# A change to a kernel

A Trainium2 kernel in raw Bass. Each change is traced through the code before it is run; then its result is given, and at the end why.

## The inputs

From the reference program:

~~~python
kernel_name = 'mk_decoder_postln_d1_seqx_r4_2c579a'
~~~

The reference program's inputs, by name, type and shape:

~~~text
x: float32 [8, 512, 256]
ctx_1024: float32 [8, 1024, 256]
L0_attn_Wq: float32 [1024, 256]
L0_attn_Wk: float32 [1024, 256]
L0_attn_Wv: float32 [256, 256]
L0_attn_Wdl: float32 [192, 256]
L0_attn_Wdt: float32 [16, 256]
L0_attn_Wout: float32 [256, 256]
L0_attn_A_log: float32 [16]
L0_attn_dt_bias: float32 [16]
L0_attn_Lp: float32 [16, 12]
L0_attn_ln_g: float32 [256]
L0_attn_ln_b: float32 [256]
L0_xattn_Wq: float32 [256, 256]
L0_xattn_Wk: float32 [256, 256]
L0_xattn_Wv: float32 [256, 256]
L0_xattn_Wo: float32 [256, 256]
L0_xattn_bo: float32 [256]
L0_ffn_gate_w: float32 [32, 256]
L0_ffn_gate_b: float32 [32]
L0_ffn_w1: float32 [32, 257, 1024]
L0_ffn_w2: float32 [32, 1025, 256]
~~~

## The kernel

This version passes the check below. Parts that the changes do not touch are left out, as marked.

~~~python
from contextlib import ExitStack
import numpy as np
import concourse.bass as bass
from concourse import mybir
F32 = mybir.dt.float32
BF16 = mybir.dt.bfloat16
ALU = mybir.AluOpType
ACT = mybir.ActivationFunctionType
AX_X = mybir.AxisListType.X
P = 128
B, T, D = 8, 512, 256
H, S, HD = 16, 64, 16
LV = 12
KV = 1024
# ... lines 15 to 33 left out
def jobs(names):
    return {n: k for k, n in enumerate(names)}
# ... lines 36 to 61 left out
def prologue(nc, sh, dram):
    with ExitStack() as ctx:
# ... lines 64 to 87 left out
        def _(sp):
# ... lines 89 to 101 left out
        def _(pool):
# ... lines 103 to 112 left out
        def _(pe):
# ... lines 114 to 129 left out
        def _(dve):
# ... lines 131 to 158 left out
        def _(act):
# ... lines 160 to 171 left out
        last = nc.vector.bn_aggr(mv[:, g, :], stats[:, g, :])
    return last
SECTIONS = ("pro", "first", "mid", "last", "tail")
class Lane:
    def __init__(self, lists, slots):
# ... lines 177 to 179 left out
        self.per_batch = n["mid"]
        assert self.per_batch % slots == 0
        self.start = {"pro": 0, "first": n["pro"], "mid": n["pro"] + n["first"]}
        self.start["last"] = self.start["mid"] + (B - 2) * n["mid"]
# ... lines 184 to 187 left out
    def count(self, sec, b, name):
        return self.latest(sec, b, (name, 0))
    def latest(self, sec, b, *needs):
        k = self.start[sec] + 1 + max(self.position(sec, name) + added for name, added in needs if name is not None)
        return k + (b - 1) * self.per_batch if sec == "mid" else k
    def position(self, sec, name):
        if name[0] == "before":
            return self.index["mid"][name[1:]] - self.per_batch
        return self.index[sec][name]
def sections(eng, body):
    body("pro", 0)
    body("first", 0)
    with eng.Fori(1, B - 1) as b:
        body("mid", b)
    body("last", B - 1)
    body("tail", B)
def flags(sec):
    return sec not in ("pro", "tail"), sec in ("mid", "last", "tail"), sec in ("first", "mid")
def sa_pair(sec, i, lag):
    now, prev, _ = flags(sec)
    p = i - lag
    return (p if now else None) if p >= 0 else (p + PAIRS if prev else None)
def sa_jobs(section):
    now, prev, nxt = flags(section)
# ... lines 212 to 214 left out
    for i in range(PAIRS if now else 5):
# ... lines 216 to 220 left out
        if i == 2 and nxt:
# ... lines 222 to 235 left out
def self_attention(nc, sh, dram):
    with ExitStack() as ctx:
# ... lines 238 to 279 left out
        act_full, act_evac = sem("sa_act_full"), sem("sa_act_evac")
        dve_full, dve_evac = sem("sa_dve_full"), sem("sa_dve_evac")
# ... lines 282 to 290 left out
        def _(sp):
# ... lines 292 to 300 left out
            def body(sec, b):
                now, prev, nxt = flags(sec)
                if now and nxt:
                    sp.wait_ge(act_full, SA_ACT.count(sec, b, ("qk", 0)))
                    sp.dma_start(xtv[:], x_of(b + 1)).then_inc(xv_loaded, 16)
                    sp.wait_ge(act_full, SA_ACT.count(sec, b, ("qk", PAIRS - 1)))
# ... lines 307 to 310 left out
        def _(pe):
            def body(sec, b):
                now, prev, nxt = flags(sec)
                def before(i, name):
                    return (name, i - 1) if i else ("before", name, PAIRS - 1)
                def take_a(name, after=None):
                    pe.wait_ge(act_evac, SA_ACT.latest(sec, b, (name, 0), (after, ACT_SLOTS)))
                    return psA[:, SA_ACT.slot(sec, name)]
                def take_v(name):
                    pe.wait_ge(dve_evac, SA_DVE.count(sec, b, name))
                    return psV[:, SA_DVE.slot(sec, name)]
                def evacuated_a(name):
                    pe.wait_ge(act_evac, SA_ACT.latest(sec, b, (name, ACT_SLOTS)))
# ... lines 324 to 346 left out
                for i in range(PAIRS if now else 5):
                    p = sa_pair(sec, i, 0)
                    if p is not None:
# ... lines 350 to 352 left out
                        for n, w in enumerate((wq, wk)):
# ... lines 354 to 365 left out
                    if p is not None:
                        out = take_a(("state", i), after=before(i, "ktok"))
                        pe.wait_ge(vp_ready, b * PAIRS + (i - 2 + 1))
                        for g, (s0, n) in enumerate(((0, 8), (4, 4), (8, 4), (12, 3))):
# ... lines 370 to 391 left out
                    if p is not None:
                        out = take_v(("far", i))
                        evacuated_a(("state", i))
                        for g, (s0, n) in enumerate(((0, 3), (3, 4), (7, 4), (11, 5))):
# ... lines 396 to 409 left out
                    if i == 2 and nxt:
# ... lines 411 to 427 left out
        def _(act):
            def body(sec, b):
                now, prev, nxt = flags(sec)
                bn = b + 1 if now else 0
                def full(name):
                    act.wait_ge(act_full, SA_ACT.count(sec, b, name))
                    return psA[:, SA_ACT.slot(sec, name)]
                def evacuate_values():
                    if now:
                        act.wait_ge(v_copied, b + 1)
                    for n in range(2):
                        src = full(("vl", n))
                        nc.scalar.copy(VL[:, 2 * n:2 * n + 2, :], src.rearrange("p (g c) -> p g c", c=BANK)[:, :, 0:NV]
                                       ).then_inc(act_evac, 1)
# ... lines 442 to 459 left out
                if sec == "pro":
                    act.nop().then_inc(act_evac, ACT_SLOTS)
# ... lines 462 to 467 left out
                for i in range(PAIRS):
                    if now:
                        src = full(("qk", i))
# ... lines 471 to 474 left out
                        last.then_inc(act_evac, 1)
                    if i < (PAIRS if now else 6) and sa_pair(sec, i, 2) is not None:
                        src = full(("state", i))[:, 0:512].rearrange("q (s c) -> q s c", c=32)
# ... lines 478 to 481 left out
                        last.then_inc(act_evac, 1)
                    if sa_pair(sec, i, 1) is not None:
                        nc.scalar.copy(Kt[:], full(("ktok", i))[:, 0:T]).then_inc(act_evac, 1)
                    if sa_pair(sec, i, 2) is not None:
                        nc.scalar.copy(nearT[:].rearrange("q h t -> q (h t)"), full(("near", i))[:, 0:2 * P]
                                       ).then_inc(act_evac, 1)
                    if i == 5 and prev:
                        normalise(0)
                    if i == 2 and nxt:
                        evacuate_values()
                    if i == 2 and prev:
                        nc.scalar.copy(YT[:, 1, :], full(("yT", 1))[:, 0:T]).then_inc(act_evac, 1)
                    if i == 3 and nxt:
                        level_exponentials()
                    if i == 4 and nxt:
                        distances()
                    if i == 6 and nxt:
                        decays()
                    if i == 7 and now:
                        nc.scalar.copy(YT[:, 0, :], full(("yT", 0))[:, 0:T]).then_inc(act_evac, 1)
# ... lines 502 to 505 left out
        def _(pool):
# ... lines 507 to 509 left out
            for n, c in enumerate(coefficients):
# ... lines 511 to 517 left out
            def body(sec, b):
                now, prev, nxt = flags(sec)
# ... lines 520 to 524 left out
                def level_logits():
                    pool.wait_ge(act_evac, SA_ACT.count(sec, b, ("vl", 1)) + ACT_SLOTS)
# ... lines 527 to 566 left out
                def decay_factors():
                    decb = sh.dec[:, :, :, bass.ds(b * H, H)]
                    for n, (level, mask) in enumerate(((0, M6A), (0, M6B), (1, M7))):
# ... lines 570 to 574 left out
                def copy_values():
                    if prev:
                        pool.wait_ge(act_full, SA_ACT.count(sec, b, ("near", 1)))
# ... lines 578 to 596 left out
                for i in range(PAIRS):
# ... lines 598 to 605 left out
                    if i == 3 and nxt:
                        level_logits()
                        differences()
                    if i in POLY and nxt:
# ... lines 610 to 612 left out
        def _(dve):
# ... lines 614 to 616 left out
            def body(sec, b):
                now, prev, nxt = flags(sec)
                bn = b + 1 if now else 0
                def full(name):
                    dve.wait_ge(dve_full, SA_DVE.count(sec, b, name))
                    return psV[:, SA_DVE.slot(sec, name)]
# ... lines 623 to 657 left out
                def output_factors():
# ... lines 659 to 662 left out
                    for n, (level, mask) in enumerate(((0, U6A), (0, U6B), (1, U7))):
# ... lines 664 to 668 left out
                if sec == "pro":
                    dve.nop().then_inc(dve_evac, DVE_SLOTS)
# ... lines 671 to 676 left out
                for i in range(PAIRS):
                    p = sa_pair(sec, i, 3)
                    if p is not None:
                        yv = Y[:].rearrange("p g (h c) -> p h g c", c=HD)
                        near = full(("nearT", i))[:, 0:2 * P].rearrange("p (h g c) -> p h g c", h=2, c=BLK)
                        for hh in range(2):
                            last = nc.vector.tensor_tensor(yv[:, 2 * p + hh], yv[:, 2 * p + hh], near[:, hh, :, 0:HD], ALU.add)
                        last.then_inc(dve_evac, 1)
# ... lines 685 to 687 left out
                    if p is not None:
                        nc.vector.tensor_tensor(
                            Wn[:, p % 2], full(("score", i))[:, 0:2 * G * BLK].rearrange("p (g h s) -> p h g s", g=G, h=2),
                            NEAR[:, 2 * p:2 * p + 2], ALU.mult).then_inc(dve_evac, 1)
# ... lines 692 to 698 left out
                    if p is not None:
                        src = full(("far", i))
# ... lines 701 to 704 left out
                        ).then_inc(dve_evac, 1)
                        dve.drain()
                        yp = Y[:, :, 32 * p:32 * p + 32]
                        nc.vector.tensor_reduce(yp, tmp[:, :, 0:3, :].rearrange("p g s c -> p g c s"), AX_X, ALU.add)
# ... lines 709 to 717 left out
                    if i == 2 and nxt:
                        spread_sums()
                    if i in (3, 4) and prev:
                        for g in (2 * i - 6, 2 * i - 5):
                            src = full(("out", g))
                            nc.vector.tensor_tensor(o[:, g, :], src[:, 0:D], xb[:, g, :], ALU.add).then_inc(dve_evac, 1)
# ... lines 724 to 736 left out
                    if i == 7 and nxt:
# ... lines 738 to 748 left out
        names = [f"n{k}" for k in range(len(shape))]
        sizes = {n: v for n, v in zip(names[1:], shape[1:])}
        ap = ap.bitcast(BF16) if dt == BF16 else ap
        return ap if len(shape) == 1 else ap.rearrange(f"p ({' '.join(names)}) -> p {' '.join(names)}", **sizes)
def load_group_weights(sp, sh, dram, which, n, e0):
    dst = sh.w1[n][:] if which == 1 else sh.w2[n][:]
    dst = dst.rearrange("p (e c) -> p e c", e=EG)
    for j in range(EG):
        e = bass.ds(e0 + j, 1)
        if which == 1:
            src = dram["w1"][e, 0:D, :].rearrange("o (p k) n -> p (o k n)", k=KD)
        else:
            src = dram["w2"][e, 0:F, :].rearrange("o (p c) n -> p (o c n)", c=FC)
        sp.dma_start(dst[:, j, :], src).then_inc((sh.w1_loaded if which == 1 else sh.w2_loaded)[n], 16)
QUADS, KT = 4, KV // P
STEPS = QUADS * KT
LEAD = 12
TAIL_STEPS = 20
CA_SCALE = HD ** -0.5
ROWS = 6 * HD
Q_PARTS = (0, 0, 1, 0, 2, 1)
K_PARTS = (0, 1, 0, 2, 0, 1)
def max_step(pos):
    return [("m", pos, k) for k in range(4)], ([("nmT", pos // KT - 1)] if pos % KT == 0 and pos else [])
def ca_jobs(section):
    a, v = [], []
    if section == "pro":
        a = ["x1T", "q", ("k", 0), ("k", 1), ("v", 0)]
        for pos in range(LEAD):
            m, n = max_step(pos)
            v += m + n
        return a, v
# ... lines 781 to 786 stand in the diff
        if prev:
            if s == 2:
                v.append(("otr", 3))
            if s == 4:
                a.append("oT")
            if s in (6, 7):
                v += [("wo", 2 * (s - 6)), ("wo", 2 * (s - 6) + 1)]
            if s == 12:
                a.append("x2T")
            v += {13: ["lg"], 17: ["p8T"], 18: ["mg"], 19: ["mT"]}.get(s, [])
        if now and s % KT == 2 and s > KT:
            v.append(("otr", s // KT - 1))
# ... lines 799 to 807 stand in the diff
CA_ACT = Lane({s: ca_jobs(s)[0] for s in SECTIONS}, 2)
CA_DVE = Lane({s: ca_jobs(s)[1] for s in SECTIONS}, 3)
def per_batch(sec, b, n, k):
    return b * n + k
def cross_attention(nc, sh, dram):
    with ExitStack() as ctx:
        def sb(name, shape, dt=F32):
            return ctx.enter_context(nc.sbuf_tensor(name, shape, dt))
        def sem(name):
            return ctx.enter_context(nc.semaphore(name))
        early, half, scores, values = Region(sh.w1[0]), Region(sh.w2[0]), Region(sh.w1[1]), Region(sh.w2[1])
        KP, QP = early.take(2, 3, KV, dt=BF16), early.take(2, 3, T, dt=BF16)
        R, cT, wq = early.take(KV), early.take(KD, KV), early.take(KD, D)
        Kst, Qst = zip(*((r.take(8, KV, dt=BF16), r.take(8, T, dt=BF16)) for r in (half, scores)))
        x1T, xs = half.take(KD, T), half.take(G, D)
        wk, wv = scores.take(KD, D), scores.take(KD, D)
        Vc = values.take(KT, H, BLK)
        Pr = values.take(4, 2 * T)
        wo, zero = sb("cwo", [P, KD, D]), sb("zero", [P, 1])
        gw = sb("gw", [P, KD, E])
        gb, bo = sb("gb", [E, 1]), sb("bo", [P, D])
        x2T, oT = sb("x2T", [P, KD, T]), sb("oT", [P, KD, T])
        mx = sb("mx", [P, 2, 16, 2])
        nm, nr = sb("nm", [P, 16]), sb("nr", [P, 16])
        NM = sb("NM", [P, 8, 16], BF16)
        nmT = sb("nmT", [48, P], BF16)
        OT = sb("OT", [P, T])
        rec = sb("rec", [P, G, 4])
        O = sb("O", [P, G, D])
        o2 = sb("o2", [P, G, D])
        stats, mv, rstd = sb("cstats", [P, G, 6]), sb("cmv", [P, G, 2]), sb("crstd", [P, G, 1])
# ... lines 839 to 844 left out
        psV = ctx.enter_context(nc.psum_tensor("cpsV", [P, 3, BANK], F32))
        acc = ctx.enter_context(nc.psum_tensor("cacc", [P, BANK], F32))
        qk_loaded, w_loaded, ctx_loaded, zeroed = sem("ca_wqk"), sem("ca_w"), sem("ca_ctx"), sem("ca_zeroed")
        act_full, act_evac = sem("ca_act_full"), sem("ca_act_evac")
        dve_full, dve_evac = sem("ca_dve_full"), sem("ca_dve_evac")
# ... lines 850 to 852 left out
        av_done, acc_evac, o_ready = sem("ca_av_done"), sem("ca_acc_evac"), sem("ca_o_ready")
# ... lines 854 to 856 left out
        def parts(eng, ops, n, count):
            eng.wait_ge(whole_ready, count)
            if n < 2:
                high, mid, low, r = KP[:, n, 0, :], KP[:, n, 1, :], KP[:, n, 2, :], R[:]
            else:
                high, mid, low = QP[:, :, 0, :], QP[:, :, 1, :], QP[:, :, 2, :]
# ... lines 863 to 868 left out
            ops.tensor_tensor(mid, r, zeros, ALU.add)
            eng.drain()
            ops.tensor_tensor(low, r, mid, ALU.subtract)
# ... lines 872 to 875 left out
        def _(sp):
# ... lines 877 to 888 left out
            def stack_max(b, q):
                sp.wait_ge(nmt_ready, b * QUADS + q + 1)
                sp.dma_start(Qst[q // 2][ROWS:ROWS + 3, 4 * (q % 2):4 * (q % 2) + 4, :].rearrange("p h t -> p (h t)"),
                             nmT[:]).then_inc(nm_stacked, 16)
            def body(sec, b):
                now, prev, nxt = flags(sec)
# ... lines 895 to 897 left out
                if now:
                    if prev:
                        sp.wait_ge(act_full, CA_ACT.count(sec, b, ("s", 0, 1)))
                    stack(b, 1)
                    if nxt:
                        sp.wait_ge(act_full, CA_ACT.count(sec, b, ("v", 1)))
                        sp.dma_start(cT[:], ctx_b(b + 1)).then_inc(ctx_loaded, 16)
                    else:
                        sp.wait_ge(stacked, b * 384 + 384)
                        sp.wait_ge(act_full, CA_ACT.count(sec, b, ("v", 1)))
# ... lines 908 to 910 left out
                    if not nxt:
                        sp.wait_ge(act_full, CA_ACT.count(sec, b, ("s", 16, 1)))
                        load_group_weights(sp, sh, dram, 2, 0, 0)
                    if nxt:
                        sp.wait_ge(act_full, CA_ACT.count(sec, b, ("s", 16, 1)))
# ... lines 916 to 919 left out
                if now:
                    stack_max(b, 3)
                    if nxt:
                        stack_max(b + 1, 0)
                    else:
                        sp.wait_ge(act_full, CA_ACT.count(sec, b, ("s", STEPS - 1, 1)))
                        load_group_weights(sp, sh, dram, 1, 1, EG)
                        sp.wait_ge(av_done, B * STEPS)
# ... lines 928 to 931 left out
        def _(pe):
            def body(sec, b):
                now, prev, nxt = flags(sec)
                def take_a(name, after=None):
                    pe.wait_ge(act_evac, CA_ACT.latest(sec, b, (name, 0), (after, 2)))
                    return psA[:, CA_ACT.slot(sec, name)]
                def take_v(name, after=None):
                    pe.wait_ge(dve_evac, CA_DVE.latest(sec, b, (name, 0), (after, 3)))
                    return psV[:, CA_DVE.slot(sec, name)]
                def evacuated_a(name):
                    pe.wait_ge(act_evac, CA_ACT.count(sec, b, name) + 2)
# ... lines 943 to 954 left out
                                                    cT[:, k, n * BANK:(n + 1) * BANK], start=(k == 0), stop=(k == KD - 1))
                    last.then_inc(act_full, 1)
                def project_q():
                    out = take_a("q", after="x1T")
                    for hk in range(2):
                        for k in range(KD):
                            last = nc.tensor.matmul(out[:, hk * T:(hk + 1) * T], wq[:, k, hk * P:(hk + 1) * P], x1T[:, k, :],
                                                    start=(k == 0), stop=(k == KD - 1))
                    last.then_inc(act_full, 1)
                def project_v(hv):
                    out = take_a(("v", hv))
                    for c in range(KT):
                        for k in range(KD):
                            last = nc.tensor.matmul(out[:, c * P:(c + 1) * P], cT[:, k, c * P:(c + 1) * P],
                                                    wv[:, k, hv * P:(hv + 1) * P], start=(k == 0), stop=(k == KD - 1))
                    last.then_inc(act_full, 1)
                def max_scores(pos, *ks):
                    q = pos // KT % QUADS
                    if pos % KT == 0 and q % 2 == 0 and 0 in ks:
                        pe.wait_ge(stacked, ((b + pos // STEPS) * 2 + q // 2 + 1) * 192)
                    for k in ks:
                        out = take_v(max_step(pos)[0][k])
                        hh = 4 * (q % 2) + pos % KT // 2
                        g, half = 2 * (pos % 2) + k // 2, k % 2
                        nc.tensor.matmul(out, Qst[q // 2][0:ROWS, hh, g * P:(g + 1) * P],
                                         Kst[q // 2][0:ROWS, hh, half * BANK:(half + 1) * BANK],
                                         start=True, stop=True).then_inc(dve_full, 1)
                def max_transpose(pos):
                    for name in max_step(pos)[1]:
                        done = (pos // KT - 1)
                        pe.wait_ge(nm_ready, b * QUADS + done + 1)
# ... lines 986 to 1005 stand in the diff
                    if sec == "last":
                        return CA_ACT.start["last"] - CA_ACT.per_batch + CA_ACT.index["mid"][("v", 0)] + 1 + 2
                    back = len(CA_ACT.index["mid"]) - CA_ACT.index["mid"][("v", 0)]
                    return CA_ACT.start["mid"] + (b - 1) * CA_ACT.per_batch - back + 1 + 2
                def o_transposes(bb, q):
                    out = take_v(("otr", q))
                    pe.wait_ge(acc_evac, bb * QUADS + q + 2)
                    for g in range(G):
                        last = nc.tensor.transpose(out[:, g * P:(g + 1) * P], OT[:, g * P:(g + 1) * P], sh.ident[:])
                    last.then_inc(dve_full, 1)
                if sec == "pro":
                    transpose_x("x1T", sh.x[:, 0:G, :])
                    pe.wait_ge(qk_loaded, 16 * 2)
                    project_q()
                    pe.wait_ge(ctx_loaded, 16)
                    project_k(0)
                    project_k(1)
                    pe.wait_ge(w_loaded, 16 * 5)
                    project_v(0)
                    pe.wait_ge(zeroed, 4)
                    for pos in range(LEAD):
                        max_scores(pos, 0, 1, 2, 3)
                        max_transpose(pos)
# ... lines 1029 to 1034 stand in the diff
                        for pp in range(2):
                            out = take_a(("s", s, pp))
                            for n in range(2):
                                hh = 4 * (q % 2) + 2 * pp + n
                                last = nc.tensor.matmul(out[:, n * T:(n + 1) * T],
                                                        Kst[q // 2][0:ROWS + 3, hh, c * P:(c + 1) * P],
                                                        Qst[q // 2][0:ROWS + 3, hh, :], start=True, stop=True)
                            last.then_inc(act_full, 1)
                    if prev:
                        if s == 2:
                            o_transposes(b - 1, 3)
                        if s in (6, 7):
                            if s == 6:
                                evacuated_a("oT")
                            for g in (2 * (s - 6), 2 * (s - 6) + 1):
                                out = take_v(("wo", g))
                                for k in range(KD):
                                    last = nc.tensor.matmul(out[:, 0:D], oT[:, k, g * P:(g + 1) * P], wo[:, k, :],
                                                            start=(k == 0), stop=(k == KD - 1))
                                last.then_inc(dve_full, 1)
                        if s == 13:
                            out = take_v("lg")
                            evacuated_a("x2T")
                            for k in range(KD):
                                last = nc.tensor.matmul(out[0:E, :], gw[:, k, :], x2T[:, k, :],
                                                        start=(k == 0), stop=(k == KD - 1))
                            last.then_inc(dve_full, 1)
                        if s == 17:
                            pe.wait_ge(p8_ready, b)
                            out = take_v("p8T")
                            for g in range(G):
                                last = nc.tensor.transpose(out[:, g * P:(g + 1) * P], P8p[:, g * P:(g + 1) * P],
                                                           sh.ident[:])
                            last.then_inc(dve_full, 1)
                        if s == 18:
                            out = take_v("mg", after="p8T")
                            for g in range(G):
                                last = nc.tensor.matmul(out[0:E, 0:D], P8T[:, g, :], o2[:, g, :],
                                                        start=(g == 0), stop=(g == G - 1))
                            last.then_inc(dve_full, 1)
                        if s == 19:
                            out = take_v("mT", after="mg")
                            for k in range(KD):
                                last = nc.tensor.transpose(out[:, k * P:(k + 1) * P],
                                                           mgp[:].rearrange("e (p k) -> e k p", k=KD)[:, k, :], sh.ident[:])
# ... lines 1080 to 1088 stand in the diff
                        pe.wait_ge(o_ready, b * QUADS)
                        transpose_x("oT", O)
                    if prev and s == 12:
                        pe.wait_ge(x2_ready, b)
                        transpose_x("x2T", o2)
                    if nxt:
                        if s == 5:
                            pe.wait_ge(xs_ready, b + 1)
                            transpose_x("x1T", xs)
                        if s in (7, 10):
                            if s == 7:
                                pe.wait_ge(ctx_loaded, b * 16 + 32)
                            project_k(s // 10)
                        if s == 13:
# ... lines 1103 to 1122 stand in the diff
        @block.scalar
        def _(act):
            act.nop().then_inc(act_evac, 2)
            act.nop().then_inc(acc_evac, 1)
            def body(sec, b):
                now, prev, nxt = flags(sec)
                def full(name):
                    act.wait_ge(act_full, CA_ACT.count(sec, b, name))
                    return psA[:, CA_ACT.slot(sec, name)]
                def to_rows(name, dst):
                    nc.scalar.copy(dst[:].rearrange("p k t -> p (k t)"), full(name)).then_inc(act_evac, 1)
                def evac_whole(n, name):
                    src = full(name)
                    if sec != "pro":
                        act.wait_ge(parts_ready, (b + 1) * 3 + n)
                    elif n < 2:
                        act.wait_ge(parts_ready, n + 1)
                    nc.scalar.copy(R[:], src).then_inc(act_evac, 1)
                    act.drain().then_inc(whole_ready, 1)
                def evac_k(hk):
                    evac_whole(hk, ("k", hk))
                def evac_q():
                    evac_whole(2, "q")
                def evac_v(hv):
                    src = full(("v", hv)).rearrange("p (c h d) -> p c h d", c=KT, d=HD)
                    nc.scalar.copy(Vc[:, :, 8 * hv:8 * hv + 8, 0:HD], src).then_inc(act_evac, 1)
                if sec == "pro":
                    to_rows("x1T", x1T)
                    evac_q()
                    evac_k(0)
                    evac_k(1)
# ... lines 1154 to 1156 left out
                for s in range(STEPS if now else TAIL_STEPS):
                    if now:
                        for pp in range(2):
                            src = full(("s", s, pp))
                            if pp == 0 and (s >= 2 or prev):
                                act.wait_ge(av_done, per_batch(sec, b, STEPS, s - 1))
                            nc.scalar.activation(Pr[:, (2 * s + pp) % 4, :], src, ACT.Exp, scale=CA_SCALE
                                                 ).then_inc(act_evac, 1)
# ... lines 1165 to 1176 left out
                    if nxt:
# ... lines 1178 to 1185 left out
                    if s % KT == 0 and ((now and s) or (prev and s == 0)):
                        bb, q = (b, s // KT - 1) if s else (b - 1, 3)
                        act.wait_ge(av_done, (bb * QUADS + q + 1) * KT)
# ... lines 1189 to 1191 left out
        def _(pool):
# ... lines 1193 to 1195 left out
            nc.gpsimd.memset(Vc[:, :, :, HD:HD + 1], 1.0).then_inc(zeroed, 1)
            pool.drain()
            for k in Kst:
                nc.gpsimd.memset(k[ROWS:ROWS + 32], -1.0).then_inc(zeroed, 1)
            pool.drain()
            pool.wait_ge(zeroed, 4)
            def body(sec, b):
                now, prev, nxt = flags(sec)
                if nxt:
                    nc.gpsimd.tensor_tensor(xs[:], xb(b + 1), zero[:].unsqueeze(2).broadcast_to([P, G, D]), ALU.add
                                            ).then_inc(xs_ready, 1)
                if nxt:
                    pool.wait_ge(stacked, b * 384 + 384)
                    parts(pool, nc.gpsimd, 0, b * 3 + 4)
                if prev:
                    pool.wait_ge(var, b)
                    nc.gpsimd.tensor_tensor(rstd[:, :, 0], mv[:, :, 1], sh.eps[:, 0:G], ALU.add)
                    pool.drain()
                    nc.gpsimd.tensor_tensor(rstd[:, :, 0], rstd[:, :, 0], sh.mhalf[:, 0:G], ALU.pow).then_inc(rstd_ready, 1)
                if nxt:
                    for n in (1, 2):
                        parts(pool, nc.gpsimd, n, b * 3 + (n + 4))
            sections(pool, body)
        @block.vector
        def _(dve):
            dve.nop().then_inc(dve_evac, 3)
            dve.nop().then_inc(p8_saved, 16)
            nc.vector.memset(zero[:], 0.0)
            dve.drain().then_inc(zeroed, 1)
            def body(sec, b):
                now, prev, nxt = flags(sec)
# ... lines 1227 to 1240 stand in the diff
                        dve.drain()
                        nc.vector.tensor_copy(NM[:, 0], nm[:])
                        dve.drain()
                        nc.vector.tensor_tensor(nr[:], nm[:], NM[:, 0], ALU.subtract)
                        dve.drain()
                        nc.vector.tensor_copy(NM[:, 1], nr[:])
                        dve.drain()
                        nc.vector.tensor_tensor(NM[:, 2], nr[:], NM[:, 1], ALU.subtract).then_inc(nm_ready, 1)
                    for name in n:
                        src = full(name)
                        g_done = b * QUADS + pos // KT - 1
                        if not (sec == "pro"):
                            dve.wait_ge(nm_stacked, g_done * 16)
                        nc.vector.tensor_copy(nmT[:], src[0:48, 0:P // 2].bitcast(BF16))
                        dve.drain().then_inc(nmt_ready, 1)
                        dve.nop().then_inc(dve_evac, 1)
                def outputs(q):
                    src = full(("otr", q)).rearrange("p (g j c) -> p g j c", g=G, c=BLK)
                    nc.vector.reciprocal(rec[:], src[:, :, :, HD])
                    dve.drain()
                    ov = O[:].rearrange("p g (h c) -> p g h c", c=HD)
                    for g in range(G):
                        last = nc.vector.tensor_tensor(ov[:, g, 4 * q:4 * q + 4], src[:, g, :, 0:HD],
                                                       rec[:, g].unsqueeze(2).broadcast_to([P, 4, HD]), ALU.mult)
                    dve.drain().then_inc(o_ready, 1)
                    dve.nop().then_inc(dve_evac, 1)
                if sec == "pro":
                    for count, n in enumerate((2, 0, 1)):
                        parts(dve, nc.vector, n, count + 1)
# ... lines 1270 to 1278 stand in the diff
                        if s in (6, 7):
                            for g in (2 * (s - 6), 2 * (s - 6) + 1):
                                nc.vector.tensor_tensor(o2[:, g, :], full(("wo", g))[:, 0:D], bo[:], ALU.add
                                                        ).then_inc(dve_evac, 1)
                        if s == 8:
                            dve.drain()
                            nc.vector.tensor_tensor(o2[:], o2[:], xb(b - 1), ALU.add)
                        if s == 9:
                            dve.drain()
                            layer_norm_stats(nc, dve, o2, stats, mv).then_inc(var, 1)
                        if s == 10:
                            dve.wait_ge(rstd_ready, b)
                            for g in range(G):
                                nc.vector.tensor_scalar(o2[:, g, :], o2[:, g, :], mv[:, g, 0:1], rstd[:, g, 0:1],
                                                        ALU.subtract, ALU.mult)
                            dve.drain().then_inc(x2_ready, 1)
                        if s == 11:
                            nc.vector.tensor_copy(xb(b - 1), o2[:])
                        if s == 13:
                            nc.vector.tensor_scalar(L[:], full("lg")[0:E, :], gb[:, 0:1], None, ALU.add
                                                    ).then_inc(dve_evac, 1)
                            dve.drain()
                            nc.vector.max(m8[:], L[:])
                            dve.drain()
                            nc.vector.tensor_scalar(nm8[:], m8[:, 0:1], -1.0, None, ALU.mult)
                            nc.vector.match_replace(L2[:], m8[:], L[:], -3.0e38)
                            dve.drain().then_inc(l_ready, 1)
                        if s == 16:
                            dve.wait_ge(e_ready, b)
                            dve.wait_ge(p8_saved, b * 16)
                            nc.vector.reciprocal(rsum[:], sume[:])
                            nc.vector.tensor_tensor(P8, L[:], L2[:], ALU.subtract)
                            dve.drain()
                            nc.vector.tensor_scalar(P8, P8, rsum[:, 0:1], None, ALU.mult).then_inc(p8_ready, 1)
                        if s == 17:
                            nc.vector.tensor_copy(P8T[:], full("p8T").rearrange("p (g e) -> p g e", g=G)[:, :, 0:E]
                                                  ).then_inc(dve_evac, 1)
                        if s == 18:
                            nc.vector.tensor_copy(mg, full("mg")[0:E, 0:D]).then_inc(dve_evac, 1)
                        if s == 19:
                            nc.vector.tensor_copy(sh.mT[:, :, :, bass.ds(b - 1, 1)].rearrange("p k e o -> p k (e o)"),
                                                  full("mT")[:, 0:KD * P].rearrange("p (k e) -> p k e", k=KD)[:, :, 0:E]
                                                  ).then_inc(dve_evac, 1)
# ... lines 1322 to 1328 stand in the diff
        def sb(name, shape, dt=F32):
            return ctx.enter_context(nc.sbuf_tensor(name, shape, dt))
        def sem(name):
            return ctx.enter_context(nc.semaphore(name))
        w1 = [t[:].rearrange("p (e k f) -> p e k f", e=EG, k=KD) for t in sh.w1]
        w2 = [t[:].rearrange("p (e c d) -> p e c d", e=EG, c=FC) for t in sh.w2]
        b1r, b1T = sb("b1r", [E, F]), sb("b1T", [P, FC, E])
        mg4 = [sb(f"mg4_{n}", [P, KD, EG, BLK]) for n in range(2)]
        hS, z, hT = sb("hS", [P, F]), sb("z", [P, FC, EG, B]), sb("hT", [P, FC, EG, BLK])
        og = [sb(f"og_{n}", [P, D]) for n in range(2)]
        psH = ctx.enter_context(nc.psum_tensor("psH", [P, 2 * BANK], F32))
        psT = ctx.enter_context(nc.psum_tensor("psHT", [P, FC, P], F32))
        psO = [ctx.enter_context(nc.psum_tensor(f"psO_{n}", [P, BANK], F32)) for n in range(2)]
        psB = ctx.enter_context(nc.psum_tensor("psB", [P, BANK], F32))
        b_loaded, b1_full, zeroed, mg_ready = sem("ex_b"), sem("ex_b1"), sem("ex_zeroed"), sem("ex_mg")
        h_full, h_evac, ht_full, z_ready, h_ready = (
            sem("ex_h_full"), sem("ex_h_evac"), sem("ex_ht_full"), sem("ex_z"), sem("ex_h_ready"))
        o_full, o_evac, o_saved = sem("ex_o_full"), sem("ex_o_evac"), sem("ex_o_saved")
        block = ctx.enter_context(nc.Block())
        @block.sync
        def _(sp):
            sp.dma_start(b1r[:], dram["w1"][:, D, :]).then_inc(b_loaded, 16)
            sp.dma_start(sh.b2[:], dram["w2"][:, F, :]).then_inc(sh.b2_loaded, 16)
            for n in range(2):
                sp.dma_start(sh.p8[n][:], sh.p8_dram[:, n * T:(n + 1) * T]).then_inc(sh.p8_loaded[n], 16)
            with sp.Fori(1, GROUPS // 2) as it:
                for n in range(2):
                    sp.wait_ge(h_full, it * 2 + n + 1)
                    load_group_weights(sp, sh, dram, 1, n, it * (2 * EG) + EG * n)
                    sp.wait_ge(o_full, it * 2 + n + 1)
                    load_group_weights(sp, sh, dram, 2, n, it * (2 * EG) + EG * n)
        @block.gpsimd
        def _(pool):
# ... lines 1362 to 1370 left out
        def _(pe):
# ... lines 1372 to 1406 left out
        def _(act):
# ... lines 1408 to 1424 left out
        def _(dve):
# ... lines 1426 to 1437 left out
def combine(nc, sh, dram, out):
    with ExitStack() as ctx:
# ... lines 1440 to 1452 left out
        full, summed, var, rstd_ready, y_ready = sem("co_full"), sem("co_summed"), sem("co_var"), sem("co_rstd"), sem("co_y")
# ... lines 1454 to 1456 left out
        def _(sp):
# ... lines 1458 to 1460 left out
            with sp.Fori(0, B // 2 - 1) as it:
                for n in range(2):
                    sp.wait_ge(full, it * 2 + n + 1)
                    sp.dma_start(p8[n][:], sh.p8_dram[:, bass.ds(it * (2 * T) + (2 + n) * T, T)]).then_inc(sh.p8_loaded[n], 16)
        @block.tensor
        def _(pe):
            pe.nop().then_inc(summed, 2)
            def batch(b, n, count):
                pe.wait_ge(sh.p8_loaded[n], count * 16 + 16)
                pe.wait_ge(summed, count * 2 + n + 1)
# ... lines 1471 to 1474 left out
                last.then_inc(full, 1)
# ... lines 1476 to 1483 left out
        def _(dve):
            dve.wait_ge(sh.b2_loaded, 16)
            for n, part in enumerate((oall[:, 0:2], oall[:, 2:B])):
# ... lines 1487 to 1489 left out
            with dve.Fori(0, B // 2) as it:
                for n in range(2):
                    dve.wait_ge(full, it * 2 + n + 1)
# ... lines 1493 to 1498 left out
        def _(pool):
# ... lines 1500 to 1511 left out
        def _(act):
# ... lines 1513 to 1527 left out
def decoder_layer(nc, dram, out):
    sh = Shared()
    with ExitStack() as ctx:
# ... lines 1531 to 1544 left out
        with ExitStack() as weights:
            sh.w1, sh.w2 = ([weights.enter_context(nc.sbuf_tensor(f"w{k}_{n}", [P, WCOLS], F32)) for n in range(2)]
# ... lines 1547 to 1584 left out
~~~

## The check

Each version is built for the chip and then run in the instruction-level simulator with its race detector on. The run must end, and the outputs must be finite and agree with the reference within bounds. A version can fail by a data race, a semaphore race, a deadlock, NaN or inf, wrong values, a read of memory that it has not written, or a refusal by the build. The simulator fills memory that was never written with NaN and refuses most reads of bytes that still belong to an earlier tile.

## Change 1, to the kernel above

~~~diff
--- before.py
+++ after.py
@@ -781,6 +781,9 @@
     now, prev, nxt = section != "tail", section != "first", section in ("first", "mid")
     for s in range(STEPS if now else TAIL_STEPS):
         if now:
+            m, n = max_step(s + LEAD)
+            if nxt or s + LEAD < STEPS:
+                v += m[:2]
             a += [("s", s, 0), ("s", s, 1)]
             if s == 2:
                 a.append(("v", 1))
@@ -799,9 +802,8 @@
         if nxt:
             a += {5: ["x1T"], 7: [("k", 0)], 10: [("k", 1)], 13: ["q"], 20: [("v", 0)]}.get(s, [])
         if now:
-            m, n = max_step(s + LEAD)
             if nxt or s + LEAD < STEPS:
-                v += m
+                v += m[2:]
             if nxt or s + LEAD <= STEPS:
                 v += n
     return a, v
@@ -986,20 +988,19 @@
                         out = take_v(name)
                         nc.tensor.transpose(out[:, 0:P // 2].bitcast(BF16), NM[:].rearrange("p a b -> p (a b)"),
                                             sh.identb[:]).then_inc(dve_full, 1)
-                def values(bb, s, *heads):
+                def values(bb, s):
                     q, c = s // KT, s % KT
-                    if c == 0 and 0 in heads:
+                    if c == 0:
                         pe.wait_ge(acc_evac, bb * QUADS + q + 1)
                         if q == 0:
                             pe.wait_ge(act_evac, v0_evacuated(bb))
                         if q == 2:
                             evacuated_a(("v", 1))
-                    for jj in heads:
+                    for jj in range(4):
                         last = nc.tensor.matmul(acc[BLK * jj:BLK * (jj + 1), :], Vc[:, c, 4 * q + jj, :],
                                                 Pr[:, (2 * s + jj // 2) % 4, (jj % 2) * T:(jj % 2 + 1) * T],
                                                 start=(c == 0), stop=(c == KT - 1))
-                    if 3 in heads:
-                        last.then_inc(av_done, 1)
+                    last.then_inc(av_done, 1)
                 def v0_evacuated(bb):
                     if sec == "first":
                         return CA_ACT.count("pro", 0, ("v", 0)) + 2
@@ -1029,6 +1030,15 @@
                     return
                 for s in range(STEPS if now else TAIL_STEPS):
                     q, c = s // KT, s % KT
+                    maxima = now and (nxt or s + LEAD < STEPS)
+                    if now and s:
+                        pe.wait_ge(act_evac, CA_ACT.count(sec, b, ("s", s - 1, 1)) + 2)
+                        values(b, s - 1)
+                    elif prev and s == 0:
+                        pe.wait_ge(act_evac, CA_ACT.start[sec] + 2 + ((b - 1) * CA_ACT.per_batch if sec == "mid" else 0))
+                        values(b - 1, STEPS - 1)
+                    if maxima:
+                        max_scores(s + LEAD, 0, 1)
                     if now:
                         if c == 0:
                             pe.wait_ge(nm_stacked, (b * QUADS + q + 1) * 16)
@@ -1080,9 +1090,6 @@
                             last.then_inc(dve_full, 1)
                     if now and c == 2 and q:
                         o_transposes(b, q - 1)
-                    maxima = now and (nxt or s + LEAD < STEPS)
-                    if maxima:
-                        max_scores(s + LEAD, 0, 1)
                     if now and s == 2:
                         project_v(1)
                     if prev and s == 4:
@@ -1103,20 +1110,8 @@
                             project_q()
                         if s == 20:
                             project_v(0)
-                    if now and s:
-                        pe.wait_ge(act_evac, CA_ACT.count(sec, b, ("s", s - 1, 1)) + 2)
-                        values(b, s - 1, 0, 1)
-                    elif prev and s == 0:
-                        pe.wait_ge(act_evac, CA_ACT.start[sec] + 2 + ((b - 1) * CA_ACT.per_batch if sec == "mid" else 0))
-                        values(b - 1, STEPS - 1, 0, 1)
                     if maxima:
-                        max_scores(s + LEAD, 2)
-                    if now and s:
-                        values(b, s - 1, 2, 3)
-                    elif prev and s == 0:
-                        values(b - 1, STEPS - 1, 2, 3)
-                    if maxima:
-                        max_scores(s + LEAD, 3)
+                        max_scores(s + LEAD, 2, 3)
                     if now and (nxt or s + LEAD <= STEPS):
                         max_transpose(s + LEAD)
             sections(pe, body)
@@ -1227,14 +1222,18 @@
                 def full(name):
                     dve.wait_ge(dve_full, CA_DVE.count(sec, b, name))
                     return psV[:, CA_DVE.slot(sec, name)]
-                def max_jobs(pos, with_scores=True):
-                    m, n = max_step(pos)
+                def row_maxima(pos, *ks):
+                    m, _ = max_step(pos)
+                    q = pos // KT % QUADS
+                    for k in ks:
+                        row = pos % KT // 2 * 4 + 2 * (pos % 2) + k // 2
+                        nc.vector.tensor_reduce(mx[:, q % 2, row, k % 2:k % 2 + 1], full(m[k]), AX_X, ALU.max
+                                                ).then_inc(dve_evac, 1)
+                def max_jobs(pos, *ks, with_scores=True):
+                    _, n = max_step(pos)
                     q = pos // KT % QUADS
                     if with_scores:
-                        for k, name in enumerate(m):
-                            row = pos % KT // 2 * 4 + 2 * (pos % 2) + k // 2
-                            nc.vector.tensor_reduce(mx[:, q % 2, row, k % 2:k % 2 + 1], full(name), AX_X, ALU.max
-                                                    ).then_inc(dve_evac, 1)
+                        row_maxima(pos, *ks)
                     if with_scores and pos % KT == KT - 1:
                         dve.drain()
                         nc.vector.tensor_reduce(nm[:], mx[:, q % 2], AX_X, ALU.max)
@@ -1270,9 +1269,11 @@
                     dve.wait_ge(w_loaded, 16 * 5)
                     dve.wait_ge(zeroed, 4)
                     for pos in range(LEAD):
-                        max_jobs(pos)
+                        max_jobs(pos, 0, 1, 2, 3)
                     return
                 for s in range(STEPS if now else TAIL_STEPS):
+                    if now and (nxt or s + LEAD < STEPS):
+                        row_maxima(s + LEAD, 0, 1)
                     if prev:
                         if s == 2:
                             outputs(3)
@@ -1322,7 +1323,7 @@
                     if now and s % KT == 2 and s > KT:
                         outputs(s // KT - 1)
                     if now and (nxt or s + LEAD <= STEPS):
-                        max_jobs(s + LEAD, nxt or s + LEAD < STEPS)
+                        max_jobs(s + LEAD, 2, 3, with_scores=nxt or s + LEAD < STEPS)
             sections(dve, body)
 def experts(nc, sh, dram):
     with ExitStack() as ctx:
~~~

### Trace

1. The hunks, in order.
- `ca_jobs`: `m[:2]` of step s+12 moves to the front of the step's `v` list. `m[2:]` and `n` stay at the end. The `a` list is unchanged.
- `values`: the heads argument goes. Four heads are issued together into `acc`, then `av_done` is incremented.
- PE step start: the `act_evac` wait, `values`, and `max_scores(s+LEAD, 0, 1)` now precede the `("s", s, pp)` scores.
- PE middle and end: the old `max_scores` and split `values` go. `max_scores(..., 2, 3)` stays before `max_transpose`.
- DVE: `row_maxima(pos, *ks)` is split from `max_jobs`, runs k=0,1 at step start and k=2,3 at the end. The prologue passes all four.
Touched: `cpsV` (3 banks), `cacc`, `mx`, `Pr`, `Vc`, `Kst`, `Qst`, and the semaphores `dve_full`, `dve_evac`, `act_evac`, `av_done`, `acc_evac`, `stacked`.

2. Do the three orders of the V lane agree? At s=2 in mid, the list gives m14.0, m14.1, otr3, m14.2, m14.3. PE issues `max_scores(14,0,1)`, `o_transposes(b-1,3)`, `max_scores(14,2,3)`. DVE does `row_maxima(14,0,1)`, `outputs(3)`, then k=2,3. At s=18 the list is m30.0, m30.1, mg, otr1, m30.2, m30.3, and both engines follow it. At s=4 it is m16.0..3 then nmT1, and the transpose comes last on both. All three agree.

3. The guards at the ends: in "last", s=19 gives pos 31, so all four maxima exist. At s=20, pos 32, `s + LEAD < STEPS` is false, so no m jobs; `s + LEAD <= STEPS` adds nmT3 alone. PE skips `maxima` but calls `max_transpose(32)`. DVE calls `max_jobs(32, 2, 3, with_scores=False)`, which skips `row_maxima` and handles n. In the tail `now` is false everywhere. `n` is assigned under the first `if now` and read under the second, same trip. Job counts per section do not change, so the divisibility assertion and section starts stand.

4. Slot reuse: job number N waits for `dve_evac >= N` with 3 credits given first, hence for job N-3 evacuated, and takes the bank that job held. In an ordinary step, m.0 waits for the previous step's m.1, and m.1 waits for the previous m.2. Banks are therefore free when written. The `after="p8T"` and `after="mg"` waits are computed from the new positions and require those jobs themselves evacuated.

5. Here the scores of step s depend on DVE finishing step s-1. Can that close a cycle?
- DVE step 10 waits `rstd_ready`. The pool first needs `parts` 0, whose `whole_ready` comes from the k0 evacuation at step 7, then `var` from DVE step 9. None needs PE step 11.
- DVE step 13 needs lg from PE step 13, which needs the x2T evacuation. PE issues x2T in step 12, and `x2_ready` comes from DVE step 10.
- DVE step 16 waits `e_ready`. The ScalarE lines producing it are left out. Its input `l_ready` comes at DVE step 13, so nothing printed ties it to scores of step 17.
No printed line closes a cycle; the hidden one is a residual risk.

6. Does the earlier `values` wait for something that now follows it? At s=1, PE waits for `("s",0,1)` evacuated; PE issued that score in step 0. ScalarE at s=1 waits for `av_done >= b*32`, supplied by `values(b-1,31)` at PE step 0. At s=9, ScalarE wants b*32+8, supplied by `values(b,7)` at PE step 8. In the first section, s=0 takes neither branch and ScalarE waits only from s=2, for value 1, supplied at PE step 1. At s=31 it wants b*32+30, supplied by `values(b,29)` at step 30. This does not cycle.

7. `Pr` has four slots, two per step, so step s reuses those of s-2. The ScalarE wait for s-1 completed value steps covers s-2. The Trainium skill's TensorE page says MATMULs complete in program order, so the single increment on the fourth head covers the other three. The ring holds.

8. The accumulator: `values(b,8)` at step 9 has c=0 and waits `acc_evac >= b*4+2`. ScalarE evacuates `acc` in its step 8 after `av_done >= (b*4+1)*8`, met by `values(b,7)` at PE step 8. Its exponentials there need nothing later than PE step 8 scores. At the batch boundary, step 0 issues `values(b-1,31)`, ScalarE evacuates in its step 0, and `values(b,0)` waits `b*4+1` at step 1. Heads sit at partitions 32jj, so each start flag clears its own quadrant, as the skill's PSUM page states. No accumulation is cut.

9. Is `Vc` overwritten too soon? Heads 8..15 are rewritten after `project_v(1)` at step 2, behind `values(b-1,31)` at step 0. Heads 0..7 are rewritten after `project_v(0)` at step 20, behind `values(b,15)` at step 16. Fresh data are awaited through `v0_evacuated(bb)` at c=q=0 and `evacuated_a(("v", 1))` at q=2, met at step 17. Both directions are ordered.

10. The earlier `stacked` wait: pos 16 at s=4 needs (2b+2)*192, from `stack(b,1)`, which waits only for `("s",0,1)` among the printed score waits. Pos 32 at s=20 needs (2b+3)*192. SP waits for `("s",16,1)` before the region left out that leads to it, and `stack_max(b,3)`, which needs PE step 20's transpose, is printed afterwards. Neither wait needs the step's own scores. `0 in ks` is true on the early call, so the wait still stands before the first read.

11. Overwrites by DMA: the last-batch reload of `w2[0]` follows `("s",16,1)`. Readers of `Kst[0]` are scores through s=15 and maxima through pos 15, both earlier in PE order. `w1[1]` follows `("s",31,1)`, past the last maxima at s=19. `w2[1]` follows `av_done` of 256. Moving maxima earlier only helps.

12. DVE scratch: at pos 7 mod 8, `row_maxima` k=0,1 then k=2,3 fill `mx[:, q % 2]`, and a `dve.drain()` precedes the reduction to `nm`. The next step writes the other half of `mx`. The formula for `row` is unchanged, all four k reach it once per pos, and `full(m[k])` resolves the same names. The new code in front of `outputs` or the norm steps touches none of their buffers, and their drains remain.

13. Weighing: no wrong count, bank or stale buffer emerged. The riskiest dependence is the scores waiting behind DVE's previous step; the printed producers precede it, while `e_ready` has its producer out of sight. The riskiest access is the `Pr` reuse, closed by `act.wait_ge(av_done, per_batch(sec, b, STEPS, s - 1))`. The forecast is a pass, with a hang as the remaining possibility.

Verdict before the run: it passes the check (chance of passing: 88 in 100).

### Result

The version passed the check. It also gave the right result on a Trainium2 chip.

## Why change 1 passed

A near version failed with a data race:

~~~text
PsumBankConflict: PSUM bank conflict (core 0): DVE READ(cpsV) and the earlier PE WRITE(cpsV) both use PSUM bank 4, partitions 0-31, and nothing orders them: the earlier instruction is PE instruction #3160 and engine DVE is only synchronized with PE instructions through #3151.
Prior Instruction I-4182 :  PE Matmult out=[dt.float32@cpsV_set+384:[[1536, 128], [1, 128]]] in=[dt.float32@ident_set:[[128, 128], [1, 128]], dt.float32@OT_set+384:[[512, 128], [1, 128]]] start_tensor_calc=True stop_tensor_calc=True is_transpose=True tile_size=(128, 128) tile_position=(0, 0)  update:S[ca_dve_full]++1
[cut]
~~~

From that version to this one:

~~~diff
--- before.py
+++ after.py
@@ -782,4 +782,7 @@
     for s in range(STEPS if now else TAIL_STEPS):
         if now:
+            m, n = max_step(s + LEAD)
+            if nxt or s + LEAD < STEPS:
+                v += m[:2]
             a += [("s", s, 0), ("s", s, 1)]
             if s == 2:
@@ -800,7 +803,6 @@
             a += {5: ["x1T"], 7: [("k", 0)], 10: [("k", 1)], 13: ["q"], 20: [("v", 0)]}.get(s, [])
         if now:
-            m, n = max_step(s + LEAD)
             if nxt or s + LEAD < STEPS:
-                v += m
+                v += m[2:]
             if nxt or s + LEAD <= STEPS:
                 v += n
@@ -1221,12 +1223,16 @@
                     dve.wait_ge(dve_full, CA_DVE.count(sec, b, name))
                     return psV[:, CA_DVE.slot(sec, name)]
-                def max_jobs(pos, with_scores=True):
-                    m, n = max_step(pos)
+                def row_maxima(pos, *ks):
+                    m, _ = max_step(pos)
+                    q = pos // KT % QUADS
+                    for k in ks:
+                        row = pos % KT // 2 * 4 + 2 * (pos % 2) + k // 2
+                        nc.vector.tensor_reduce(mx[:, q % 2, row, k % 2:k % 2 + 1], full(m[k]), AX_X, ALU.max
+                                                ).then_inc(dve_evac, 1)
+                def max_jobs(pos, *ks, with_scores=True):
+                    _, n = max_step(pos)
                     q = pos // KT % QUADS
                     if with_scores:
-                        for k, name in enumerate(m):
-                            row = pos % KT // 2 * 4 + 2 * (pos % 2) + k // 2
-                            nc.vector.tensor_reduce(mx[:, q % 2, row, k % 2:k % 2 + 1], full(name), AX_X, ALU.max
-                                                    ).then_inc(dve_evac, 1)
+                        row_maxima(pos, *ks)
                     if with_scores and pos % KT == KT - 1:
                         dve.drain()
@@ -1264,7 +1270,9 @@
                     dve.wait_ge(zeroed, 4)
                     for pos in range(LEAD):
-                        max_jobs(pos)
+                        max_jobs(pos, 0, 1, 2, 3)
                     return
                 for s in range(STEPS if now else TAIL_STEPS):
+                    if now and (nxt or s + LEAD < STEPS):
+                        row_maxima(s + LEAD, 0, 1)
                     if prev:
                         if s == 2:
@@ -1316,5 +1324,5 @@
                         outputs(s // KT - 1)
                     if now and (nxt or s + LEAD <= STEPS):
-                        max_jobs(s + LEAD, nxt or s + LEAD < STEPS)
+                        max_jobs(s + LEAD, 2, 3, with_scores=nxt or s + LEAD < STEPS)
             sections(dve, body)
 def experts(nc, sh, dram):
~~~

The easiest place to break is the V lane. One ordered list gives each job both its count and its `cpsV` bank. PE writes that bank after `take_v`, and DVE reads it after `dve.wait_ge(dve_full, CA_DVE.count(sec, b, name))`. A count identifies a job only if PE issues jobs in list order; this rule comes from the code.

The near version's PE already issued `max_scores(s + LEAD, 0, 1)` first, but its list kept `v += m` at the end of the step. In mid at s=2, PE therefore ran m14.0, m14.1, otr3, while the list said otr3, m14.0. The increment of m14.0 satisfied DVE's count for otr3, so DVE could read otr3's bank while the transposes were still to come. The message fits: a PE transpose of `OT_set+384` into `cpsV`, with DVE synchronised only through #3151 while the write is #3160. The part of the message shown does not print the DVE instruction; `outputs` is the likely reader, and the step s is not named.

Here `v += m[:2]` stands first in the step and `v += m[2:]` last, and DVE matches with `row_maxima(s + LEAD, 0, 1)` at the front. List, PE and DVE agree at every s, the boundary guards included. Each count again implies that the named job's own bank is complete, and `dve_evac` protects its reuse.

The trace in hindsight. The forecast was right. Step 2 decided it: it compared the list with the PE and DVE orders at s=2, 18 and 4, which is exactly what the near version got wrong. Step 5 is false in "scores of step s depend on DVE finishing step s-1": m.1 needs the job three places earlier, the previous step's m.2 in an ordinary step, or its m.3 when an nmT job stands between, so DVE need not finish that step. Its conclusion about cycles does not suffer. Step 5 left `e_ready` open because the producer is left out, and step 10 relied partly on SP lines left out; the completed runs settle both doubts about a hang.

To carry over. When jobs that share a counted semaphore and rotating banks are moved within a step, compare the job list, the producer's issue order and the consumer's order at steps with extra jobs and at the guarded ends.
